# Residual split of weight chunks 3 to 13 moved from load, copy and subtract to casting and accumulating GpSimd DMAs

A Trainium2 kernel in raw Bass, reviewed for correctness before it was run.

## The reference

~~~python
import numpy as np
import jax
import jax.numpy as jnp
def _softmax(x, axis=-1):
    return jax.nn.softmax(x, axis=axis)
def _gelu(x):
    return jax.nn.gelu(x, approximate=True)
def _silu(x):
    return jax.nn.silu(x)
def _sigmoid(x):
    return jax.nn.sigmoid(x)
def _layernorm(x, axis=-1, eps=1e-05):
    m = jnp.mean(x, axis=axis, keepdims=True)
    v = jnp.var(x, axis=axis, keepdims=True)
    return (x - m) / jnp.sqrt(v + eps)
def _scatter_add(tgt, idx, src, axis=0):
    return tgt.at[idx].add(src)
def _segment_sum(src, seg, n):
    return jax.ops.segment_sum(src, seg, n)
kernel_name = 'mk_seq_preln_d1_jaxref_r8_ccb9d7'
def setup_inputs(seed: int=0):
    np.random.seed(seed)
    _w = jnp.asarray
    def _L0_attn_setup():
        import jax, jax.numpy as jnp
        import numpy as np
        B, S, D = (2, 512, 256)
        H, HKV, DH = (16, 4, 128)
        CHUNK = 64
        GROUPS = H // HKV
        def _alibi_slopes(n_heads):
            i = jnp.arange(1, n_heads + 1, dtype=jnp.float32)
            return jnp.exp2(-8.0 * i / n_heads)
        def _rope(x):
            s, d = (x.shape[2], x.shape[3])
            inv_freq = 1.0 / 10000.0 ** (jnp.arange(0, d, 2, dtype=jnp.float32) / d)
            freqs = jnp.arange(s, dtype=jnp.float32)[:, None] * inv_freq[None, :]
            cos = jnp.concatenate([jnp.cos(freqs), jnp.cos(freqs)], axis=-1)
            sin = jnp.concatenate([jnp.sin(freqs), jnp.sin(freqs)], axis=-1)
            x1, x2 = (x[..., :d // 2], x[..., d // 2:])
            rot = jnp.concatenate([-x2, x1], axis=-1)
            return x * cos[None, None] + rot * sin[None, None]
        def _lightning_attn(q, k, v):
            b, h, s, dh = q.shape
            nc = s // CHUNK
            lam = _alibi_slopes(h)
            r = jnp.arange(CHUNK, dtype=jnp.float32)
            diff = r[:, None] - r[None, :]
            diag = jnp.where(diff >= 0, jnp.exp(-lam[:, None, None] * diff), 0.0)
            q_dec = jnp.exp(-lam[:, None] * (r + 1.0))
            k_dec = jnp.exp(-lam[:, None] * (CHUNK - 1.0 - r))
            blk = jnp.exp(-lam * CHUNK)
            qc = q.reshape(b, h, nc, CHUNK, dh).transpose(2, 0, 1, 3, 4)
            kc = k.reshape(b, h, nc, CHUNK, dh).transpose(2, 0, 1, 3, 4)
            vc = v.reshape(b, h, nc, CHUNK, dh).transpose(2, 0, 1, 3, 4)
            def step(kv, inp):
                qi, ki, vi = inp
                scores = jnp.einsum('bhid,bhjd->bhij', qi, ki) * diag[None]
                o_intra = jnp.einsum('bhij,bhje->bhie', scores, vi)
                o_inter = jnp.einsum('bhid,bhde->bhie', qi * q_dec[None, :, :, None], kv)
                kv = blk[None, :, None, None] * kv + jnp.einsum('bhjd,bhje->bhde', ki * k_dec[None, :, :, None], vi)
                return (kv, o_intra + o_inter)
            kv0 = jnp.zeros((b, h, dh, dh), q.dtype)
            _, o = jax.lax.scan(step, kv0, (qc, kc, vc))
            return o.transpose(1, 2, 0, 3, 4).reshape(b, h, s, dh)
        key = jax.random.key(seed)
        ks = jax.random.split(key, 5)
        sc = 0.02
        return {'x': jax.random.normal(ks[0], (B, S, D), jnp.float32), 'wq': jax.random.normal(ks[1], (H * DH, D), jnp.float32) * sc, 'wk': jax.random.normal(ks[2], (HKV * DH, D), jnp.float32) * sc, 'wv': jax.random.normal(ks[3], (HKV * DH, D), jnp.float32) * sc, 'wo': jax.random.normal(ks[4], (D, H * DH), jnp.float32) * sc}
    _L0_attn_in = _L0_attn_setup()
    def _L0_ffn_setup():
        import jax, jax.numpy as jnp
        import numpy as np
        B, S, D, H = (4, 256, 256, 1024)
        def fwht(x):
            orig_shape = x.shape
            n = orig_shape[-1]
            x = x.reshape(-1, n)
            h = 1
            while h < n:
                xb = x.reshape(-1, n // (2 * h), 2, h)
                a = xb[:, :, 0, :]
                b = xb[:, :, 1, :]
                x = jnp.stack([a + b, a - b], axis=2).reshape(-1, n)
                h *= 2
            scale = jnp.asarray(1.0 / np.sqrt(n), dtype=x.dtype)
            return (x * scale).reshape(orig_shape)
        key = jax.random.key(seed)
        kx, k1, k2, k3 = jax.random.split(key, 4)
        x = jax.random.normal(kx, (B, S, D), dtype=jnp.float32)
        W1 = jax.random.normal(k1, (H, D), dtype=jnp.float32) * (1.0 / np.sqrt(D))
        W2 = jax.random.normal(k2, (D, H), dtype=jnp.float32) * (1.0 / np.sqrt(H))
        W3 = jax.random.normal(k3, (H, D), dtype=jnp.float32) * (1.0 / np.sqrt(D))
        return {'x': x, 'W1': W1, 'W2': W2, 'W3': W3}
    _L0_ffn_in = _L0_ffn_setup()
    _d = {'L0_attn_x': _L0_attn_in['x'], 'L0_attn_wq': _L0_attn_in['wq'], 'L0_attn_wk': _L0_attn_in['wk'], 'L0_attn_wv': _L0_attn_in['wv'], 'L0_attn_wo': _L0_attn_in['wo'], 'L0_ffn_W1': _L0_ffn_in['W1'], 'L0_ffn_W2': _L0_ffn_in['W2'], 'L0_ffn_W3': _L0_ffn_in['W3']}
    _x0 = _d['L0_attn_x']
    _d['L0_attn_x'] = jax.random.normal(jax.random.fold_in(jax.random.key(seed), 1), (4, 256, 256), dtype=_x0.dtype)
    del _x0
    return _d
def reference(L0_attn_x, L0_attn_wq, L0_attn_wk, L0_attn_wv, L0_attn_wo, L0_ffn_W1, L0_ffn_W2, L0_ffn_W3):
    def _L0_attn_ref(x, wq, wk, wv, wo):
        import jax, jax.numpy as jnp
        import numpy as np
        B, S, D = (2, 512, 256)
        H, HKV, DH = (16, 4, 128)
        CHUNK = 64
        GROUPS = H // HKV
        def _alibi_slopes(n_heads):
            i = jnp.arange(1, n_heads + 1, dtype=jnp.float32)
            return jnp.exp2(-8.0 * i / n_heads)
        def _rope(x):
            s, d = (x.shape[2], x.shape[3])
            inv_freq = 1.0 / 10000.0 ** (jnp.arange(0, d, 2, dtype=jnp.float32) / d)
            freqs = jnp.arange(s, dtype=jnp.float32)[:, None] * inv_freq[None, :]
            cos = jnp.concatenate([jnp.cos(freqs), jnp.cos(freqs)], axis=-1)
            sin = jnp.concatenate([jnp.sin(freqs), jnp.sin(freqs)], axis=-1)
            x1, x2 = (x[..., :d // 2], x[..., d // 2:])
            rot = jnp.concatenate([-x2, x1], axis=-1)
            return x * cos[None, None] + rot * sin[None, None]
        def _lightning_attn(q, k, v):
            b, h, s, dh = q.shape
            nc = s // CHUNK
            lam = _alibi_slopes(h)
            r = jnp.arange(CHUNK, dtype=jnp.float32)
            diff = r[:, None] - r[None, :]
            diag = jnp.where(diff >= 0, jnp.exp(-lam[:, None, None] * diff), 0.0)
            q_dec = jnp.exp(-lam[:, None] * (r + 1.0))
            k_dec = jnp.exp(-lam[:, None] * (CHUNK - 1.0 - r))
            blk = jnp.exp(-lam * CHUNK)
            qc = q.reshape(b, h, nc, CHUNK, dh).transpose(2, 0, 1, 3, 4)
            kc = k.reshape(b, h, nc, CHUNK, dh).transpose(2, 0, 1, 3, 4)
            vc = v.reshape(b, h, nc, CHUNK, dh).transpose(2, 0, 1, 3, 4)
            def step(kv, inp):
                qi, ki, vi = inp
                scores = jnp.einsum('bhid,bhjd->bhij', qi, ki) * diag[None]
                o_intra = jnp.einsum('bhij,bhje->bhie', scores, vi)
                o_inter = jnp.einsum('bhid,bhde->bhie', qi * q_dec[None, :, :, None], kv)
                kv = blk[None, :, None, None] * kv + jnp.einsum('bhjd,bhje->bhde', ki * k_dec[None, :, :, None], vi)
                return (kv, o_intra + o_inter)
            kv0 = jnp.zeros((b, h, dh, dh), q.dtype)
            _, o = jax.lax.scan(step, kv0, (qc, kc, vc))
            return o.transpose(1, 2, 0, 3, 4).reshape(b, h, s, dh)
        b, s, _ = x.shape
        q = jnp.einsum('bsd,ed->bse', x, wq).reshape(b, s, H, DH).transpose(0, 2, 1, 3)
        k = jnp.einsum('bsd,ed->bse', x, wk).reshape(b, s, HKV, DH).transpose(0, 2, 1, 3)
        v = jnp.einsum('bsd,ed->bse', x, wv).reshape(b, s, HKV, DH).transpose(0, 2, 1, 3)
        q = _rope(q)
        k = _rope(k)
        k = jnp.repeat(k, GROUPS, axis=1)
        v = jnp.repeat(v, GROUPS, axis=1)
        o = _lightning_attn(q, k, v)
        o = o.transpose(0, 2, 1, 3).reshape(b, s, H * DH)
        return jnp.einsum('bse,de->bsd', o, wo)
    def _L0_ffn_ref(x, W1, W2, W3):
        import jax, jax.numpy as jnp
        import numpy as np
        B, S, D, H = (4, 256, 256, 1024)
        def fwht(x):
            orig_shape = x.shape
            n = orig_shape[-1]
            x = x.reshape(-1, n)
            h = 1
            while h < n:
                xb = x.reshape(-1, n // (2 * h), 2, h)
                a = xb[:, :, 0, :]
                b = xb[:, :, 1, :]
                x = jnp.stack([a + b, a - b], axis=2).reshape(-1, n)
                h *= 2
            scale = jnp.asarray(1.0 / np.sqrt(n), dtype=x.dtype)
            return (x * scale).reshape(orig_shape)
        up_gate = jnp.einsum('bsd,hd->bsh', x, W1)
        up_lin = jnp.einsum('bsd,hd->bsh', x, W3)
        hidden = jax.nn.silu(up_gate) * up_lin
        hidden = fwht(hidden)
        out = jnp.einsum('bsh,dh->bsd', hidden, W2)
        return out
    x = L0_attn_x
    x = x + _L0_attn_ref(_layernorm(x, axis=-1), L0_attn_wq, L0_attn_wk, L0_attn_wv, L0_attn_wo)
    x = x + _L0_ffn_ref(_layernorm(x, axis=-1), L0_ffn_W1, L0_ffn_W2, L0_ffn_W3)
    return x
_drawn_inputs = setup_inputs
def setup_inputs(seed=0):
    import zlib
    import numpy as np
    out = dict(_drawn_inputs(seed))
    spreads = {}
    factors = {}
    for name, (base, spread) in spreads.items():
        noise = np.random.default_rng([zlib.crc32(name.encode()), seed]).standard_normal(out[name].shape)
        drawn = base * np.exp(spread * noise) if base else spread * noise
        out[name] = jnp.asarray(drawn.astype(out[name].dtype))
    for name, factor in factors.items():
        out[name] = (out[name] * factor).astype(out[name].dtype)
    return out
~~~

## The kernel before

This version passed the check below.

Parts that the change does not touch are left out, as marked.

~~~python
from contextlib import ExitStack
import numpy as np
import concourse.bass as bass
from concourse import mybir
F32 = mybir.dt.float32
F32R = mybir.dt.float32r
ALU = mybir.AluOpType
ACT = mybir.ActivationFunctionType
P = 128
D = 256
KD = D // P
SEQ = 256
NSEQ = 4
HALVES = 2
TOK = NSEQ * SEQ // HALVES
BH = TOK // SEQ
TT = TOK // P
HEADS = 16
KVH = 4
PAIRS = HEADS // 2
PPG = PAIRS // KVH
HID = 1024
HT = HID // P
EPS = 1e-5
UNITS = HALVES * PAIRS
CH = 1024
AT_K, AT_V, AT_Q, AT_O = 0, CH, 2 * CH, 6 * CH
W_COLS = 10 * CH
AT_W2 = AT_K
AT_FF = AT_Q
CHUNKS = [("wv", 0, AT_V), ("wq", 0, AT_Q), ("wk", 0, AT_K), ("wq", 1, AT_Q + CH), ("wo", 0, AT_O),
          ("wq", 2, AT_Q + 2 * CH), ("wo", 1, AT_O + CH), ("wq", 3, AT_Q + 3 * CH), ("wo", 2, AT_O + 2 * CH),
          ("wo", 3, AT_O + 3 * CH),
          ("w1", 0, AT_FF), ("w3", 0, AT_FF + CH), ("w1", 1, AT_FF + 2 * CH), ("w3", 1, AT_FF + 3 * CH),
          ("w2", 0, AT_W2), ("w2", 1, AT_W2 + CH)]
CHUNK_NO = {(w, i): n for n, (w, i, _) in enumerate(CHUNKS)}
SLOTS = 3
FIRST_CHUNKS = 5
FIRST = ((2, 0, D), (1, 0, D), (1, D, 2 * D))
FIRST_OF = {n: at for n, _, at in FIRST}
WARM_FIRST, WARM_NEXT = 13, 1
LOW_ON_DVE = (0, 3, 5, 7)
START = [("X", 0, k) for k in range(KD)] + [("K", 0, 0), ("Q", 0, 0), ("Q", 0, 1), ("V", 0, 0), ("V", 0, 1), ("V", 0, 2), ("V", 0, 3), ("Q", 0, 2), ("Q", 0, 3)]
def queries(u):
    c, p = divmod(u + 2, PAIRS)
    return [("Q", c, 2 * p), ("Q", c, 2 * p + 1)] if u + 2 < UNITS else []
def key(u):
    c, p = divmod(u + 2, PAIRS)
    return [("K", c, p // PPG)] if u + 2 < UNITS and p % PPG == 0 else []
def values(u):
    return [("V", 1, t) for t in range(TT)] if u == PAIRS else []
def turned(u):
    c, p = divmod(u, PAIRS)
    return [("X", c + 1, k) for k in range(KD)] if p == PAIRS - 3 else []
def unit_chunk(u):
    if u < PAIRS:
        return FIRST_CHUNKS + u if FIRST_CHUNKS + u < CHUNK_NO[("w1", 0)] else None
    return {9: CHUNK_NO[("w1", 0)], 11: CHUNK_NO[("w3", 0)],
            12: CHUNK_NO[("w1", 1)], 13: CHUNK_NO[("w3", 1)]}.get(u)
LIN = START + [i for u in range(UNITS) for i in values(u)[:2] + queries(u) + values(u)[2:] + key(u) + turned(u)]
LIN_NO = {item: n for n, item in enumerate(LIN)}
ROPE = [i for i in LIN if i[0] in "KQ"]
ROPE_NO = {item: n for n, item in enumerate(ROPE)}
V_NO = {item: n for n, item in enumerate(i for i in LIN if i[0] == "V")}
X_NO = {item: n for n, item in enumerate(i for i in LIN if i[0] == "X")}
SUM_ON_DVE = (0, 1, 2, 3)
ROPE_LOW_ON_DVE = (0, 1, 2, 3)
S_FIRST0, S_SECOND, S_FIRST1 = range(3)
S_OF_SEQ = (S_FIRST0, S_FIRST1)
W2_TILES = 4
FIRST_UNIT = 4
def build(nc, x, wk, wv, wq, wo, w1, w3, w2, cos, sin, decay, ident, hadamard, out):
    dram = {"wk": wk, "wv": wv, "wq": wq, "wo": wo, "w1": w1, "w3": w3, "w2": w2}
    with ExitStack() as ctx:
        def sb(name, shape, dt=F32):
            return ctx.enter_context(nc.sbuf_tensor(name, shape, dt))
        def sem(name):
            return ctx.enter_context(nc.semaphore(name))
        w_hi = sb("w_hi", [P, W_COLS], F32R)
        w_lo = sb("w_lo", [P, W_COLS], F32R)
        w_raw = sb("w_raw", [P, SLOTS, CH])
        x_sb = sb("x_sb", [P, HALVES * TT, D])
        xn = sb("xn", [P, TT, D])
# ... lines 84 to 108 left out
        bank = [ctx.enter_context(nc.psum_tensor(f"bank{i}", [P, 512], F32)) for i in range(8)]
# ... lines 110 to 121 left out
        xn_flat = xn[:, :, :].rearrange("p t d -> p (t d)")
        x_loaded = [sem(f"x_loaded{i}") for i in range(NSEQ)]
        ident_loaded, tables_loaded = sem("ident_loaded"), sem("tables_loaded")
        first_loaded = [sem(f"first_loaded{i}") for i in range(len(FIRST))]
        first_hi, first_lo = sem("first_hi"), sem("first_lo")
        decay_loaded = [sem(f"decay_loaded{i}") for i in range(4)]
        had_loaded = sem("had_loaded")
        w_loaded = [sem(f"w_loaded{s}") for s in range(SLOTS)]
        stored, zeroed = sem("stored"), sem("zeroed")
        w_hi_done, had_done = sem("w_hi_done"), sem("had_done")
        w_lo_dve, w_lo_pool = sem("w_lo_dve"), sem("w_lo_pool")
        stats_done, mv_done, eps_done = sem("stats_done"), sem("mv_done"), sem("eps_done")
        half_set, rstd_done = sem("half_set"), sem("rstd_done")
        xn_dve, xn_act = sem("xn_dve"), sem("xn_act")
        shift_done = sem("shift_done")
        lin_full, lin_free = sem("lin_full"), sem("lin_free")
        x_hi_done, v_hi_done = sem("x_hi_done"), sem("v_hi_done")
        swapped, rope_parts = sem("swapped"), sem("rope_parts")
        rope_sum_dve, rope_sum_pool = sem("rope_sum_dve"), sem("rope_sum_pool")
        rope_lo_dve, rope_lo_pool = sem("rope_lo_dve"), sem("rope_lo_pool")
        rope_hi = sem("rope_hi")
        s_full, mask_done, p_hi_done = sem("s_full"), sem("mask_done"), sem("p_hi_done")
        p_lo_done = sem("p_lo_done")
        o_full, o_hi_done, o_lo_done = sem("o_full"), sem("o_hi_done"), sem("o_lo_done")
        y_full, x2_done = sem("y_full"), sem("x2_done")
        up_full, silu_done, hid_done = sem("up_full"), sem("silu_done"), sem("hid_done")
        hid_hi_done, hid_lo_done = sem("hid_hi_done"), sem("hid_lo_done")
        fly_done, w2_hi_done, w2_lo_done = sem("fly_done"), sem("w2_hi_done"), sem("w2_lo_done")
        t_full, t_hi_done, t_free = sem("t_full"), sem("t_hi_done"), sem("t_free")
        down_full, out_done = sem("down_full"), sem("out_done")
        block = ctx.enter_context(nc.Block())
        def wait_low_weights(engine, n):
            on_dve = sum(m <= n for m in LOW_ON_DVE)
            if n in LOW_ON_DVE:
                engine.wait_ge(w_lo_dve, on_dve)
            else:
                engine.wait_ge(w_lo_pool, n + 1 - on_dve)
        def wait_rope_sum(engine, r):
            on_dve = sum(m <= r for m in SUM_ON_DVE)
            if r in SUM_ON_DVE:
                engine.wait_ge(rope_sum_dve, on_dve)
            else:
                engine.wait_ge(rope_sum_pool, r + 1 - on_dve)
        def wait_rope_low(engine, r):
            on_dve = sum(m <= r for m in ROPE_LOW_ON_DVE)
            if r in ROPE_LOW_ON_DVE:
                engine.wait_ge(rope_lo_dve, on_dve)
            else:
                engine.wait_ge(rope_lo_pool, r + 1 - on_dve)
        def lin_bank(n):
            return bank[n] if n < len(bank) else bank[n % 2]
        def rope_dst(item):
            kind, _, n = item
# ... lines 175 to 179 left out
        def w2_tile(w, h):
            return w[:, AT_W2:AT_W2 + 2 * CH].rearrange("p (c a d) -> p c a d", c=2, a=HT)[:, :, h, :]
        @block.sync
        def _(sp):
            def load_first(i):
                n, a, b = FIRST[i]
                w, j, _ = CHUNKS[n]
                sp.dma_start(w_raw[:, n % SLOTS, a:b], dram[w][j][:, a:b]).then_inc(first_loaded[i], 16)
            def load_chunk(n):
                if n >= SLOTS:
                    wait_low_weights(sp, n - SLOTS)
                w, i, _ = CHUNKS[n]
                a = FIRST_OF.get(n, 0)
                sp.dma_start(w_raw[:, n % SLOTS, a:], dram[w][i][:, a:]).then_inc(w_loaded[n % SLOTS], 16)
            def load_x(i):
                sp.dma_start(x_sb[:, 2 * i:2 * i + 2, :], x[i]).then_inc(x_loaded[i], 16)
            def load_decay(i):
                sp.dma_start(decay_sb[:, 4 * i:4 * i + 4, :], decay[i]).then_inc(decay_loaded[i], 16)
            load_x(0)
            load_first(0)
            load_first(1)
            load_first(2)
            load_chunk(0)
            load_chunk(1)
            sp.dma_start(cos_sb[:], cos).then_inc(tables_loaded, 16)
            sp.dma_start(sin_sb[:], sin).then_inc(tables_loaded, 16)
            load_chunk(2)
            sp.wait_ge(first_lo, len(FIRST))
            load_chunk(3)
            load_decay(0)
            load_chunk(4)
            load_decay(1)
            load_x(2)
            load_x(3)
            load_chunk(5)
            load_decay(2)
            load_decay(3)
            sp.dma_start(had_raw[:], hadamard).then_inc(had_loaded, 16)
            for n in range(6, len(CHUNKS)):
                load_chunk(n)
            for n in (0, 1, 2, 3, 4, 6):
                sp.wait_ge(out_done, n + 1)
                sp.dma_start(out[n], x_sb[:, n, :]).then_inc(stored, 16)
            sp.wait_ge(stored, 16 * HALVES * TT)
        @block.tensor
        def _(pe):
            def product(o, a_hi, a_lo, b_hi, b_lo, first, last, shared=False):
                pe.matmul(o, a_hi, b_hi, start=first, stop=False, skip_group_check=shared)
                pe.matmul(o, a_hi, b_lo, start=False, stop=False, skip_group_check=shared)
                return pe.matmul(o, a_lo, b_hi, start=False, stop=last, skip_group_check=shared)
            def lin_wait(item):
                n = LIN_NO[item]
                if n >= len(bank):
                    pe.wait_ge(lin_free, (n - 2 if n >= len(bank) + 2 else n - len(bank)) + 1)
                return lin_bank(n)
            def transpose_norm(dst, full, i, k):
# ... lines 236 to 242 left out
            def turn_first(b):
                o = lin_bank(LIN_NO[("X", 0, b)])
                for t in (2 * b, 2 * b + 1):
                    if t == 3:
# ... lines 247 to 249 left out
                    for k in range(KD):
                        at = k * SEQ + t % 2 * P
                        last = pe.transpose(o[:, at:at + P], xn[:, t, k * P:(k + 1) * P], ident_sb[:])
                last.then_inc(lin_full, 1)
            def warm(times):
                for _ in range(times):
                    pe.matmul(bank[7][:], o_hi[:, 0, 0, 0:P], o_hi[:, 0, :, :], start=True, stop=True)
            def turn(i, k):
                transpose_norm(lin_wait(("X", i, k)), lin_full, i, k)
            def project(item):
                kind, c, h = item
# ... lines 261 to 264 left out
                else:
                    wait_low_weights(pe, CHUNK_NO[chunk])
                at = (AT_K if kind == "K" else AT_Q) + h * KD * P
                for k in range(KD):
                    pe.wait_ge(lin_free, LIN_NO[("X", c, k)] + 1)
                    a = slice(at + k * P, at + (k + 1) * P)
                    last = product(o[:], w_hi[:, a], w_lo[:, a], xt_hi[:, k, :], xt_lo[:, k, :],
                                   k == 0, k == KD - 1)
                last.then_inc(lin_full, 1)
            def project_part(item, b):
                kind, c, h = item
# ... lines 276 to 284 left out
                for k in range(KD):
                    pe.wait_ge(lin_free, LIN_NO[("X", 0, b)] + 1)
                    a = slice(at + k * P, at + (k + 1) * P)
                    last = pe.matmul(o[:, i], w_hi[:, a], xt_lo[:, k, i], start=False, stop=k == KD - 1)
                if b:
                    last.then_inc(lin_full, 1)
            def project_values(c, t):
                o = lin_wait(("V", c, t))
                pe.wait_ge(lin_free, LIN_NO[("X", c, KD - 1)] + 1)
                wait_low_weights(pe, CHUNK_NO[("wv", 0)])
                for k in range(KD):
                    a, b = slice(t * P, (t + 1) * P), slice(AT_V + k * 512, AT_V + (k + 1) * 512)
                    last = product(o[:], xt_hi[:, k, a], xt_lo[:, k, a], w_hi[:, b], w_lo[:, b],
                                   k == 0, k == KD - 1)
                last.then_inc(lin_full, 1)
            def scores(u, s):
                c, p = divmod(u, PAIRS)
# ... lines 302 to 320 left out
            def attend(u, b):
                c, p = divmod(u, PAIRS)
                g = p // PPG
                pe.wait_ge(p_lo_done, 3 * u + (S_FIRST1 if b else S_SECOND) + 1)
                pe.wait_ge(lin_free, LIN_NO[("V", c, 2 * b + 1)] + 1)
                if 2 * u + b:
                    pe.wait_ge(o_lo_done, 2 * u + b)
# ... lines 328 to 334 left out
            def project_out(u, b):
                c, p = divmod(u, PAIRS)
                pe.wait_ge(o_lo_done, 2 * u + b + 1)
                wait_low_weights(pe, CHUNK_NO[("wo", p // 2)])
                if c and p == 0:
                    pe.wait_ge(x2_done, BH * (c - 1) + b + 1)
# ... lines 341 to 349 left out
            def up(c, h):
                n = c * HT + h
                wait_low_weights(pe, CHUNK_NO[("w3", h // 4)])
                if n == 0:
                    pe.wait_ge(lin_free, len(LIN))
                if n == 1:
                    pe.wait_ge(p_lo_done, 3 * UNITS - 1)
# ... lines 357 to 367 left out
            def transform(m):
# ... lines 369 to 376 left out
                pe.matmul(t_bank[m % 2][:], had[:], w2_part(w_hi, m), start=True, stop=False)
                pe.matmul(t_bank[m % 2][:], had[:], w2_part(w_lo, m), start=False, stop=True).then_inc(t_full, 1)
            def down(c, h, tiles):
                pe.wait_ge(hid_lo_done, c * HT + h + 1)
# ... lines 381 to 451 left out
            attend(3, 0)
            for u in range(FIRST_UNIT, UNITS + 1):
                if u < UNITS:
                    scores(u, S_FIRST0)
# ... lines 456 to 495 left out
        def _(act):
            def high_first(i):
                n, a, b = FIRST[i]
                at = CHUNKS[n][2]
                act.wait_ge(first_loaded[i], 16)
                act.activation(w_hi[:, at + a:at + b], w_raw[:, n % SLOTS, a:b], ACT.Copy).then_inc(first_hi, 1)
            def high_weights(n):
                _, _, at = CHUNKS[n]
                a = FIRST_OF.get(n, 0)
                act.wait_ge(w_loaded[n % SLOTS], 16 * (n // SLOTS + 1))
                if n >= CHUNK_NO[("w1", 0)]:
                    i = (at - AT_Q) // CH
                    act.wait_ge(lin_full, LIN_NO[("Q", 1, 4 * i + 3)] + 1)
                act.activation(w_hi[:, at + a:at + CH], w_raw[:, n % SLOTS, a:], ACT.Copy).then_inc(w_hi_done, 1)
            def high_x(i, k):
                n = LIN_NO[("X", i, k)]
                act.wait_ge(lin_full, n + 1)
                act.activation(xt_hi[:, k, :], lin_bank(n)[:], ACT.Copy).then_inc(x_hi_done, 1)
            def high_x_first(b):
                n = LIN_NO[("X", 0, b)]
                act.wait_ge(lin_full, n + 1)
                act.activation(xt_hi[:, :, b * SEQ:(b + 1) * SEQ], lin_bank(n)[:].rearrange("p (k t) -> p k t", k=KD),
                               ACT.Copy).then_inc(x_hi_done, 1)
            def norm_apply(i, tiles):
                half = i % HALVES
                act.wait_ge(shift_done, i + 1)
                if i:
                    act.wait_ge(lin_full, LIN_NO[("X", i - 1, KD - 1)] + 1)
                for t in tiles:
                    act.activation(xn[:, t, :], x_sb[:, half * TT + t, :], ACT.Identity, bias=shift[:, t:t + 1],
                                   scale=rstd[:, t:t + 1]).then_inc(xn_act, 1)
            def high_v(c, t):
                n = LIN_NO[("V", c, t)]
                act.wait_ge(lin_full, n + 1)
                act.activation(v_hi[:, t, :, :].rearrange("p g e -> p (g e)"), lin_bank(n)[:],
                               ACT.Copy).then_inc(v_hi_done, 1)
            def swap(item):
                n, r = LIN_NO[item], ROPE_NO[item]
                act.wait_ge(lin_full, n + 1)
                if r >= 2:
                    wait_rope_sum(act, r - 2)
                h = P // 2
                act.activation(rope_b[0:h, r % 2, :], lin_bank(n)[h:P], ACT.Copy)
                act.activation(rope_b[h:P, r % 2, :], lin_bank(n)[0:h], ACT.Copy).then_inc(swapped, 1)
            def high_rope(item):
                r = ROPE_NO[item]
                wait_rope_sum(act, r)
                act.activation(rope_dst(item)[0], qk[:, r % 2, :], ACT.Copy).then_inc(rope_hi, 1)
            def high_p(u, s):
                n = 3 * u + s
                act.wait_ge(mask_done, n + 1)
                if u:
                    act.wait_ge(o_full, 2 * u - (s == S_FIRST0))
                act.activation(p_hi[:, s, :], s_bank[s][:], ACT.Copy).then_inc(p_hi_done, 1)
            def high_o(u, b):
                act.wait_ge(o_full, 2 * u + b + 1)
                act.activation(o_hi[:, b, :, :].rearrange("p h t -> p (h t)"), o_bank[:],
                               ACT.Copy).then_inc(o_hi_done, 1)
            def silu(n):
                act.wait_ge(up_full, n + 1)
# ... lines 556 to 558 left out
            def high_hid(n):
                act.wait_ge(hid_done, n + 1)
                if n < 4:
                    act.wait_ge(o_full, 2 * UNITS - 1 + n // 2)
                act.activation(hid_hi[:, n % HT, :], rope_b[:, n % 2, :], ACT.Copy).then_inc(hid_hi_done, 1)
            def high_w2(dc):
                _, _, at = CHUNKS[CHUNK_NO[("w2", dc)]]
                act.wait_ge(fly_done, 3 * (dc + 1))
                act.activation(w_hi[:, at:at + CH], xn_flat, ACT.Copy).then_inc(w2_hi_done, 1)
            def high_t(m):
                act.wait_ge(t_full, m + 1)
                dst = w2_part(w_hi, m) if m < W2_TILES else xt_hi[:, m - W2_TILES, :]
                act.activation(dst, t_bank[m % 2][:], ACT.Copy).then_inc(t_hi_done, 1)
            def fill(*lists):
                for items in lists:
                    for item in items:
                        if item[0] == "X":
                            high_x(*item[1:])
                        elif item[0] == "V":
                            high_v(*item[1:])
                        else:
# ... lines 580 to 587 left out
            high_x_first(1)
            high_weights(0)
            high_weights(1)
            swap(("K", 0, 0))
            swap(("Q", 0, 0))
            high_rope(("K", 0, 0))
            swap(("Q", 0, 1))
            high_v(0, 0)
            high_v(0, 1)
            high_rope(("Q", 0, 0))
            high_v(0, 2)
            high_rope(("Q", 0, 1))
            high_v(0, 3)
            high_weights(2)
            swap(("Q", 0, 2))
            high_weights(3)
            high_weights(4)
            swap(("Q", 0, 3))
            high_rope(("Q", 0, 2))
            high_p(0, S_FIRST0)
            high_p(0, S_SECOND)
            swap(("Q", 0, 4))
            high_rope(("Q", 0, 3))
            swap(("Q", 0, 5))
            high_o(0, 0)
            high_p(0, S_FIRST1)
            high_weights(5)
            high_weights(6)
            high_rope(("Q", 0, 4))
            swap(("K", 0, 1))
            high_o(0, 1)
            high_p(1, S_FIRST0)
            high_rope(("Q", 0, 5))
            swap(("Q", 0, 6))
            high_p(1, S_SECOND)
            high_weights(7)
            high_rope(("K", 0, 1))
            swap(("Q", 0, 7))
            high_p(1, S_FIRST1)
            high_o(1, 0)
            high_rope(("Q", 0, 6))
            high_p(2, S_FIRST0)
            high_p(2, S_SECOND)
            high_o(1, 1)
            swap(("Q", 0, 8))
            high_rope(("Q", 0, 7))
            swap(("Q", 0, 9))
            high_p(2, S_FIRST1)
            high_o(2, 0)
            high_weights(8)
            high_rope(("Q", 0, 8))
            swap(("K", 0, 2))
            high_o(2, 1)
            high_p(3, S_FIRST0)
            high_rope(("Q", 0, 9))
            high_p(3, S_SECOND)
            high_rope(("K", 0, 2))
            swap(("Q", 0, 10))
            swap(("Q", 0, 11))
            high_o(3, 0)
            high_p(3, S_FIRST1)
            for u in range(FIRST_UNIT, UNITS):
# ... lines 650 to 661 left out
                    high_rope(item)
                fill(queries(u)[1:])
                high_p(u, S_FIRST1)
                if u in (UNITS - 2, UNITS - 1):
                    silu(u - UNITS + 2)
                fill(values(u)[2:3])
                high_o(u, 0)
                fill(values(u)[3:])
                if unit_chunk(u) is not None:
                    high_weights(unit_chunk(u))
                if u % PAIRS == 4:
                    norm_apply(u // PAIRS + 1, range(TT))
            high_hid(0)
            high_hid(1)
            high_w2(0)
            silu(2)
            high_o(UNITS - 1, 1)
            high_hid(2)
            act.wait_ge(had_loaded, 16)
            act.activation(had[:], had_raw[:], ACT.Copy).then_inc(had_done, 1)
            silu(3)
            high_hid(3)
# ... lines 684 to 700 left out
        def _(pool):
            def inverse_deviation(n, t):
                pool.wait_ge(eps_done, n + 1)
                pool.tensor_tensor(rstd[:, t], var_eps[:, t], minus_half[:, t], ALU.pow).then_inc(rstd_done, 1)
            def rope_add(item):
                r = ROPE_NO[item]
                pool.wait_ge(rope_parts, r + 1)
                if r >= 2:
                    wait_rope_low(pool, r - 2)
                pool.tensor_tensor(qk[:, r % 2, :], rope_a[:, r % 2, :], rope_b[:, r % 2, :],
                                   ALU.add).then_inc(rope_sum_pool, 1)
            def low_rope(item):
                r = ROPE_NO[item]
                hi, lo = rope_dst(item)
                pool.wait_ge(rope_hi, r + 1)
                pool.tensor_tensor(lo, qk[:, r % 2, :], hi.bitcast(F32), ALU.subtract).then_inc(rope_lo_pool, 1)
            def low_weights(n):
                _, _, at = CHUNKS[n]
                a = FIRST_OF.get(n, 0)
                pool.wait_ge(w_hi_done, n + 1)
                pool.tensor_tensor(w_lo[:, at + a:at + CH], w_raw[:, n % SLOTS, a:],
                                   w_hi[:, at + a:at + CH].bitcast(F32), ALU.subtract).then_inc(w_lo_pool, 1)
            def butterfly(dc, step):
                n = CHUNK_NO[("w2", dc)]
                if step:
                    pool.wait_ge(fly_done, 3 * dc + step)
                else:
                    pool.wait_ge(w_loaded[n % SLOTS], 16 * (n // SLOTS + 1))
                    if dc:
                        pool.wait_ge(w2_lo_done, dc)
                    else:
                        pool.wait_ge(lin_full, LIN_NO[("X", 2, KD - 1)] + 1)
                src, dst = w_raw[:, n % SLOTS, :], xn_flat
                if step == 1:
                    src, dst = dst, src
                s, d = (a.rearrange("p (m two r) -> p m two r", m=1 << step, two=2) for a in (src, dst))
                pool.tensor_tensor(d[:, :, 0, :], s[:, :, 0, :], s[:, :, 1, :], ALU.add)
                pool.tensor_tensor(d[:, :, 1, :], s[:, :, 0, :], s[:, :, 1, :], ALU.subtract).then_inc(fly_done, 1)
            pool.memset(minus_half[:], -0.5).then_inc(half_set, 1)
            pool.memset(o_hi[:, 0, :, :].bitcast(F32), 0.0).then_inc(zeroed, 1)
            pool.wait_ge(half_set, 1)
            inverse_deviation(0, slice(0, 2))
            inverse_deviation(1, slice(2, TT))
            low_weights(1)
            low_weights(2)
            rope_add(("Q", 0, 3))
            low_weights(4)
            low_rope(("Q", 0, 3))
            rope_add(("Q", 0, 4))
            rope_add(("Q", 0, 5))
            low_rope(("Q", 0, 4))
            rope_add(("K", 0, 1))
            low_rope(("Q", 0, 5))
            low_rope(("K", 0, 1))
            rope_add(("Q", 0, 6))
            low_weights(6)
            rope_add(("Q", 0, 7))
            low_rope(("Q", 0, 6))
            low_rope(("Q", 0, 7))
            rope_add(("Q", 0, 8))
            rope_add(("Q", 0, 9))
            low_rope(("Q", 0, 8))
            rope_add(("K", 0, 2))
            low_rope(("Q", 0, 9))
            low_rope(("K", 0, 2))
            inverse_deviation(2, slice(0, TT))
            rope_add(("Q", 0, 10))
            rope_add(("Q", 0, 11))
            low_weights(8)
            for u in range(FIRST_UNIT, UNITS):
                if u:
                    before = queries(u - 1)
                    for item in before[:1]:
                        low_rope(item)
                    if u % PAIRS == 3:
                        inverse_deviation(u // PAIRS + 2, slice(0, TT))
                    for item in key(u - 1):
                        rope_add(item)
                    for item in before[1:] + key(u - 1):
                        low_rope(item)
                for item in queries(u):
                    rope_add(item)
                if unit_chunk(u) is not None and unit_chunk(u) not in LOW_ON_DVE:
                    low_weights(unit_chunk(u))
                if u >= UNITS - 2:
                    for step in range(3):
                        butterfly(u - UNITS + 2, step)
            inverse_deviation(4, slice(0, TT))
        @block.vector
        def _(dve):
            def tile_stats(i, t):
                half = i % HALVES
                if i >= HALVES:
# ... lines 794 to 802 left out
            def add_eps(i, t):
                dve.wait_ge(mv_done, TT * i + t.stop)
                dve.tensor_scalar(var_eps[:, t], mean_var[:, t, 1], EPS, None, ALU.add).then_inc(eps_done, 1)
            def norm_variance(i):
                for t in range(TT):
# ... lines 808 to 815 left out
            def norm_apply(i, tiles):
                half = i % HALVES
                dve.wait_ge(rstd_done, i + 2 if i or tiles[0] >= 2 else 1)
                if i:
                    dve.wait_ge(lin_full, LIN_NO[("X", i - 1, KD - 1)] + 1)
                if i == 3:
                    dve.wait_ge(w2_lo_done, 2)
# ... lines 823 to 825 left out
            def low_first(i):
                n, a, b = FIRST[i]
                at = CHUNKS[n][2]
                dve.wait_ge(first_hi, i + 1)
                dve.tensor_tensor(w_lo[:, at + a:at + b], w_raw[:, n % SLOTS, a:b],
                                  w_hi[:, at + a:at + b].bitcast(F32), ALU.subtract).then_inc(first_lo, 1)
            def low_weights(n):
                _, _, at = CHUNKS[n]
                dve.wait_ge(w_hi_done, n + 1)
                dve.tensor_tensor(w_lo[:, at:at + CH], w_raw[:, n % SLOTS, :], w_hi[:, at:at + CH].bitcast(F32),
                                  ALU.subtract).then_inc(w_lo_dve, 1)
            def low_x(i, k):
# ... lines 838 to 863 left out
            def rope_add(item):
# ... lines 865 to 868 left out
                dve.tensor_tensor(qk[:, r % 2, :], rope_a[:, r % 2, :], rope_b[:, r % 2, :],
                                  ALU.add).then_inc(rope_sum_dve, 1)
            def low_rope(item):
                r = ROPE_NO[item]
# ... lines 873 to 897 left out
            def add_attention(c, b):
                dve.wait_ge(y_full, BH * c + b + 1)
                tiles = x_sb[:, c * TT + 2 * b:c * TT + 2 * b + 2, :]
                dve.tensor_tensor(tiles, y_bank[b][:].rearrange("p (t d) -> p t d", t=2), tiles,
                                  ALU.add).then_inc(x2_done, 1)
            def hidden(n):
                dve.wait_ge(silu_done, n + 1)
# ... lines 905 to 917 left out
            def low_t(m):
                dve.wait_ge(t_hi_done, m + 1)
                if m < W2_TILES:
                    dst, hi = w2_part(w_lo, m), w2_part(w_hi, m)
                else:
                    dst, hi = xt_lo[:, m - W2_TILES, :], xt_hi[:, m - W2_TILES, :]
                dve.tensor_tensor(dst, t_bank[m % 2][:], hi.bitcast(F32), ALU.subtract).then_inc(t_free, 1)
            def finish(n):
                dve.wait_ge(down_full, n + 1)
                dve.tensor_tensor(x_sb[:, n, :], down_bank[n % TT][:, 0:D], x_sb[:, n, :],
                                  ALU.add).then_inc(out_done, 1)
            def fill(*lists):
                for items in lists:
                    for item in items:
                        if item[0] == "X":
                            low_x(*item[1:])
                        elif item[0] == "V":
                            low_v(*item[1:])
                        else:
# ... lines 937 to 955 left out
            low_first(2)
            low_weights(0)
            dve.wait_ge(tables_loaded, 32)
            rotate(("K", 0, 0))
# ... lines 960 to 964 left out
            low_v(0, 0)
            rope_add(("Q", 0, 1))
            low_rope(("Q", 0, 0))
            low_v(0, 1)
            low_rope(("Q", 0, 1))
            low_v(0, 2)
            low_v(0, 3)
            mask(0, S_FIRST0)
            rotate(("Q", 0, 2))
            low_weights(3)
            rope_add(("Q", 0, 2))
            rotate(("Q", 0, 3))
            low_rope(("Q", 0, 2))
            mask(0, S_SECOND)
            mask(0, S_FIRST1)
            low_p(0, S_FIRST0)
            low_p(0, S_SECOND)
            tile_stats(1, 0)
            rotate(("Q", 0, 4))
            tile_mean(1, 0)
            low_o(0, 0)
            low_p(0, S_FIRST1)
            rotate(("Q", 0, 5))
            low_weights(5)
            mask(1, S_FIRST0)
            rotate(("K", 0, 1))
            low_o(0, 1)
            tile_stats(1, 1)
            mask(1, S_SECOND)
            mask(1, S_FIRST1)
            tile_stats(1, 2)
            low_p(1, S_FIRST0)
            tile_mean(1, 1)
# ... lines 998 to 1007 left out
            low_p(2, S_SECOND)
            low_o(1, 1)
            rotate(("Q", 0, 8))
            tile_stats(1, 3)
            rotate(("Q", 0, 9))
            low_p(2, S_FIRST1)
            low_o(2, 0)
            mask(3, S_FIRST0)
            rotate(("K", 0, 2))
            low_weights(7)
            mask(3, S_SECOND)
            low_p(3, S_FIRST0)
            low_o(2, 1)
            low_p(3, S_SECOND)
            mask(3, S_FIRST1)
            tile_mean(1, 3)
            rotate(("Q", 0, 10))
            add_eps(1, slice(0, TT))
            rotate(("Q", 0, 11))
# ... lines 1027 to 1029 left out
            for u in range(FIRST_UNIT, UNITS):
# ... lines 1031 to 1041 left out
                fill(values(u)[1:2] + queries(u))
                if u in (UNITS - 2, UNITS - 1):
                    hidden(u - UNITS + 2)
                fill(values(u)[2:3])
                low_o(u, 0)
                low_p(u, S_FIRST1)
                if u == PAIRS:
                    add_attention(0, 0)
                fill(values(u)[3:])
                if unit_chunk(u) in LOW_ON_DVE:
                    low_weights(unit_chunk(u))
                i, p = u // PAIRS + 1, u % PAIRS
                for t in ((0,), (1, 2), (3,))[p] if p < 3 else ():
                    tile_stats(i, t)
                if p == 2:
                    norm_variance(i)
                if p == 3:
                    norm_shift(i, slice(0, TT))
            low_hid(0)
            low_hid(1)
# ... lines 1062 to 1095 left out
def tables():
    f = np.float32
    inv_freq = f(1.0) / f(10000.0) ** (np.arange(0, P, 2, dtype=f) / f(P))
    angle = (np.arange(SEQ, dtype=f)[None, :] * inv_freq[:, None]).astype(f).astype(np.float64)
    cos = np.concatenate([np.cos(angle)] * 2).astype(f)
    sin = np.concatenate([-np.sin(angle), np.sin(angle)]).astype(f)
    lam = np.exp2(f(-8.0) * np.arange(1, HEADS + 1, dtype=f) / f(HEADS)).astype(np.float64)
    lag = np.arange(SEQ)[None, :] - np.arange(P)[:, None]
    decay = np.where(lag[:, None, :] >= 0, np.exp(-lam[None, :, None] * np.maximum(lag, 0)[:, None, :]), 0.0)
    decay = decay.astype(f).reshape(P, 4, 4, SEQ).transpose(1, 0, 2, 3)
    signs = np.array([[-1.0 if bin(i & j).count("1") % 2 else 1.0 for j in range(P)] for i in range(P)])
    return {"cos": cos, "sin": sin, "decay": decay, "ident": np.eye(P, dtype=f),
            "hadamard": (signs / np.sqrt(HID)).astype(f)}
def layouts(x, wq, wk, wv, wo, w1, w2, w3):
    def stationary(w):
        r = w.reshape(-1, 4, P, KD, P).transpose(0, 4, 1, 3, 2)
# ... lines 1112 to 1122 left out
def kernel(L0_attn_x, L0_attn_wq, L0_attn_wk, L0_attn_wv, L0_attn_wo, L0_ffn_W1, L0_ffn_W2, L0_ffn_W3):
# ... lines 1124 to 1130 left out
    for name, a in laid.items():
        a = np.ascontiguousarray(a)
        arrays[f"in_{name}"] = a
        args[name] = nc.dram_tensor(f"in_{name}", a.shape, mybir.dt.from_np(a.dtype), kind="ExternalInput").ap()
    out = nc.dram_tensor("out", (HALVES * TT, P, D), F32, kind="ExternalOutput").ap()
# ... lines 1136 to 1139 left out
~~~

## The change

The low half of each later weight chunk is produced by DMA, so DVE and GpSimd no longer spend a full-width subtract on it. A GpSimd DMA casts the weights from DRAM straight into `w_hi`, ScalarE writes `w_lo = -w_hi`, and a second GpSimd DMA adds the same DRAM weights to `w_lo`, leaving the residual. The staging slots in `w_raw` are then needed only for chunks 0 to 2 and the two `w2` chunks. Each of chunks 3 to 13 gets its own cast and add semaphore.

~~~diff
--- before.py
+++ after.py
@@ -38,9 +38,10 @@
 FIRST_CHUNKS = 5
 FIRST = ((2, 0, D), (1, 0, D), (1, D, 2 * D))
 FIRST_OF = {n: at for n, _, at in FIRST}
 WARM_FIRST, WARM_NEXT = 13, 1
-LOW_ON_DVE = (0, 3, 5, 7)
+LOW_ON_DVE = (0,)
+ADDED = range(3, 14)
 START = [("X", 0, k) for k in range(KD)] + [("K", 0, 0), ("Q", 0, 0), ("Q", 0, 1), ("V", 0, 0), ("V", 0, 1), ("V", 0, 2), ("V", 0, 3), ("Q", 0, 2), ("Q", 0, 3)]
 def queries(u):
     c, p = divmod(u + 2, PAIRS)
     return [("Q", c, 2 * p), ("Q", c, 2 * p + 1)] if u + 2 < UNITS else []
@@ -128,8 +129,11 @@
         had_loaded = sem("had_loaded")
         w_loaded = [sem(f"w_loaded{s}") for s in range(SLOTS)]
         stored, zeroed = sem("stored"), sem("zeroed")
         w_hi_done, had_done = sem("w_hi_done"), sem("had_done")
+        w_minus = sem("w_minus")
+        w_added = {n: sem(f"w_added{n}") for n in ADDED}
+        w_cast = {n: sem(f"w_cast{n}") for n in ADDED}
         w_lo_dve, w_lo_pool = sem("w_lo_dve"), sem("w_lo_pool")
         stats_done, mv_done, eps_done = sem("stats_done"), sem("mv_done"), sem("eps_done")
         half_set, rstd_done = sem("half_set"), sem("rstd_done")
         xn_dve, xn_act = sem("xn_dve"), sem("xn_act")
@@ -151,9 +155,11 @@
         down_full, out_done = sem("down_full"), sem("out_done")
         block = ctx.enter_context(nc.Block())
         def wait_low_weights(engine, n):
             on_dve = sum(m <= n for m in LOW_ON_DVE)
-            if n in LOW_ON_DVE:
+            if n in ADDED:
+                engine.wait_ge(w_added[n], 16)
+            elif n in LOW_ON_DVE:
                 engine.wait_ge(w_lo_dve, on_dve)
             else:
                 engine.wait_ge(w_lo_pool, n + 1 - on_dve)
         def wait_rope_sum(engine, r):
@@ -186,9 +192,9 @@
                 w, j, _ = CHUNKS[n]
                 sp.dma_start(w_raw[:, n % SLOTS, a:b], dram[w][j][:, a:b]).then_inc(first_loaded[i], 16)
             def load_chunk(n):
                 if n >= SLOTS:
-                    wait_low_weights(sp, n - SLOTS)
+                    wait_low_weights(sp, n % SLOTS)
                 w, i, _ = CHUNKS[n]
                 a = FIRST_OF.get(n, 0)
                 sp.dma_start(w_raw[:, n % SLOTS, a:], dram[w][i][:, a:]).then_inc(w_loaded[n % SLOTS], 16)
             def load_x(i):
@@ -203,20 +209,17 @@
             load_chunk(1)
             sp.dma_start(cos_sb[:], cos).then_inc(tables_loaded, 16)
             sp.dma_start(sin_sb[:], sin).then_inc(tables_loaded, 16)
             load_chunk(2)
+            load_decay(0)
             sp.wait_ge(first_lo, len(FIRST))
-            load_chunk(3)
-            load_decay(0)
-            load_chunk(4)
             load_decay(1)
             load_x(2)
             load_x(3)
-            load_chunk(5)
             load_decay(2)
             load_decay(3)
             sp.dma_start(had_raw[:], hadamard).then_inc(had_loaded, 16)
-            for n in range(6, len(CHUNKS)):
+            for n in range(ADDED.stop, len(CHUNKS)):
                 load_chunk(n)
             for n in (0, 1, 2, 3, 4, 6):
                 sp.wait_ge(out_done, n + 1)
                 sp.dma_start(out[n], x_sb[:, n, :]).then_inc(stored, 16)
@@ -501,13 +504,15 @@
                 act.activation(w_hi[:, at + a:at + b], w_raw[:, n % SLOTS, a:b], ACT.Copy).then_inc(first_hi, 1)
             def high_weights(n):
                 _, _, at = CHUNKS[n]
                 a = FIRST_OF.get(n, 0)
-                act.wait_ge(w_loaded[n % SLOTS], 16 * (n // SLOTS + 1))
-                if n >= CHUNK_NO[("w1", 0)]:
-                    i = (at - AT_Q) // CH
-                    act.wait_ge(lin_full, LIN_NO[("Q", 1, 4 * i + 3)] + 1)
+                act.wait_ge(w_loaded[n % SLOTS], 16)
                 act.activation(w_hi[:, at + a:at + CH], w_raw[:, n % SLOTS, a:], ACT.Copy).then_inc(w_hi_done, 1)
+            def minus_high(n):
+                _, _, at = CHUNKS[n]
+                act.wait_ge(w_cast[n], 16)
+                act.activation(w_lo[:, at:at + CH], w_hi[:, at:at + CH].bitcast(F32), ACT.Copy,
+                               scale=-1.0).then_inc(w_minus, 1)
             def high_x(i, k):
                 n = LIN_NO[("X", i, k)]
                 act.wait_ge(lin_full, n + 1)
                 act.activation(xt_hi[:, k, :], lin_bank(n)[:], ACT.Copy).then_inc(x_hi_done, 1)
@@ -595,14 +600,14 @@
             high_v(0, 0)
             high_v(0, 1)
             high_rope(("Q", 0, 0))
             high_v(0, 2)
+            minus_high(3)
             high_rope(("Q", 0, 1))
             high_v(0, 3)
             high_weights(2)
             swap(("Q", 0, 2))
-            high_weights(3)
-            high_weights(4)
+            minus_high(4)
             swap(("Q", 0, 3))
             high_rope(("Q", 0, 2))
             high_p(0, S_FIRST0)
             high_p(0, S_SECOND)
@@ -610,18 +615,18 @@
             high_rope(("Q", 0, 3))
             swap(("Q", 0, 5))
             high_o(0, 0)
             high_p(0, S_FIRST1)
-            high_weights(5)
-            high_weights(6)
+            minus_high(5)
+            minus_high(6)
             high_rope(("Q", 0, 4))
             swap(("K", 0, 1))
             high_o(0, 1)
             high_p(1, S_FIRST0)
             high_rope(("Q", 0, 5))
             swap(("Q", 0, 6))
             high_p(1, S_SECOND)
-            high_weights(7)
+            minus_high(7)
             high_rope(("K", 0, 1))
             swap(("Q", 0, 7))
             high_p(1, S_FIRST1)
             high_o(1, 0)
@@ -633,9 +638,9 @@
             high_rope(("Q", 0, 7))
             swap(("Q", 0, 9))
             high_p(2, S_FIRST1)
             high_o(2, 0)
-            high_weights(8)
+            minus_high(8)
             high_rope(("Q", 0, 8))
             swap(("K", 0, 2))
             high_o(2, 1)
             high_p(3, S_FIRST0)
@@ -667,9 +672,9 @@
                 fill(values(u)[2:3])
                 high_o(u, 0)
                 fill(values(u)[3:])
                 if unit_chunk(u) is not None:
-                    high_weights(unit_chunk(u))
+                    minus_high(unit_chunk(u))
                 if u % PAIRS == 4:
                     norm_apply(u // PAIRS + 1, range(TT))
             high_hid(0)
             high_hid(1)
@@ -719,14 +724,24 @@
                 a = FIRST_OF.get(n, 0)
                 pool.wait_ge(w_hi_done, n + 1)
                 pool.tensor_tensor(w_lo[:, at + a:at + CH], w_raw[:, n % SLOTS, a:],
                                    w_hi[:, at + a:at + CH].bitcast(F32), ALU.subtract).then_inc(w_lo_pool, 1)
+            def cast_weights(n):
+                w, j, at = CHUNKS[n]
+                if n >= CHUNK_NO[("w1", 0)]:
+                    i = (at - AT_Q) // CH
+                    pool.wait_ge(lin_full, LIN_NO[("Q", 1, 4 * i + 3)] + 1)
+                pool.dma_start(w_hi[:, at:at + CH], dram[w][j]).then_inc(w_cast[n], 16)
+            def add_weights(n):
+                w, j, at = CHUNKS[n]
+                pool.wait_ge(w_minus, n - ADDED.start + 1)
+                pool.dma_start(w_lo[:, at:at + CH], dram[w][j], accum_op=ALU.add).then_inc(w_added[n], 16)
             def butterfly(dc, step):
                 n = CHUNK_NO[("w2", dc)]
                 if step:
                     pool.wait_ge(fly_done, 3 * dc + step)
                 else:
-                    pool.wait_ge(w_loaded[n % SLOTS], 16 * (n // SLOTS + 1))
+                    pool.wait_ge(w_loaded[n % SLOTS], 32)
                     if dc:
                         pool.wait_ge(w2_lo_done, dc)
                     else:
                         pool.wait_ge(lin_full, LIN_NO[("X", 2, KD - 1)] + 1)
@@ -741,33 +756,43 @@
             pool.wait_ge(half_set, 1)
             inverse_deviation(0, slice(0, 2))
             inverse_deviation(1, slice(2, TT))
             low_weights(1)
+            cast_weights(3)
+            cast_weights(4)
+            cast_weights(5)
             low_weights(2)
+            add_weights(3)
+            add_weights(4)
+            cast_weights(6)
             rope_add(("Q", 0, 3))
-            low_weights(4)
             low_rope(("Q", 0, 3))
+            add_weights(5)
             rope_add(("Q", 0, 4))
             rope_add(("Q", 0, 5))
             low_rope(("Q", 0, 4))
             rope_add(("K", 0, 1))
             low_rope(("Q", 0, 5))
             low_rope(("K", 0, 1))
             rope_add(("Q", 0, 6))
-            low_weights(6)
+            add_weights(6)
+            cast_weights(7)
             rope_add(("Q", 0, 7))
             low_rope(("Q", 0, 6))
             low_rope(("Q", 0, 7))
             rope_add(("Q", 0, 8))
+            add_weights(7)
+            cast_weights(8)
             rope_add(("Q", 0, 9))
             low_rope(("Q", 0, 8))
             rope_add(("K", 0, 2))
             low_rope(("Q", 0, 9))
             low_rope(("K", 0, 2))
             inverse_deviation(2, slice(0, TT))
             rope_add(("Q", 0, 10))
             rope_add(("Q", 0, 11))
-            low_weights(8)
+            add_weights(8)
+            cast_weights(9)
             for u in range(FIRST_UNIT, UNITS):
                 if u:
                     before = queries(u - 1)
                     for item in before[:1]:
@@ -779,10 +804,12 @@
                     for item in before[1:] + key(u - 1):
                         low_rope(item)
                 for item in queries(u):
                     rope_add(item)
-                if unit_chunk(u) is not None and unit_chunk(u) not in LOW_ON_DVE:
-                    low_weights(unit_chunk(u))
+                if unit_chunk(u - 1) is not None and u > FIRST_UNIT:
+                    add_weights(unit_chunk(u - 1))
+                if unit_chunk(u) is not None and u > FIRST_UNIT:
+                    cast_weights(unit_chunk(u))
                 if u >= UNITS - 2:
                     for step in range(3):
                         butterfly(u - UNITS + 2, step)
             inverse_deviation(4, slice(0, TT))
@@ -970,9 +997,8 @@
             low_v(0, 2)
             low_v(0, 3)
             mask(0, S_FIRST0)
             rotate(("Q", 0, 2))
-            low_weights(3)
             rope_add(("Q", 0, 2))
             rotate(("Q", 0, 3))
             low_rope(("Q", 0, 2))
             mask(0, S_SECOND)
@@ -984,9 +1010,8 @@
             tile_mean(1, 0)
             low_o(0, 0)
             low_p(0, S_FIRST1)
             rotate(("Q", 0, 5))
-            low_weights(5)
             mask(1, S_FIRST0)
             rotate(("K", 0, 1))
             low_o(0, 1)
             tile_stats(1, 1)
@@ -1013,9 +1038,8 @@
             low_p(2, S_FIRST1)
             low_o(2, 0)
             mask(3, S_FIRST0)
             rotate(("K", 0, 2))
-            low_weights(7)
             mask(3, S_SECOND)
             low_p(3, S_FIRST0)
             low_o(2, 1)
             low_p(3, S_SECOND)
@@ -1047,10 +1071,8 @@
                 low_p(u, S_FIRST1)
                 if u == PAIRS:
                     add_attention(0, 0)
                 fill(values(u)[3:])
-                if unit_chunk(u) in LOW_ON_DVE:
-                    low_weights(unit_chunk(u))
                 i, p = u // PAIRS + 1, u % PAIRS
                 for t in ((0,), (1, 2), (3,))[p] if p < 3 else ():
                     tile_stats(i, t)
                 if p == 2:
~~~

## The check

The check is the build for the chip, then a run in the instruction-level simulator with its race detector on. The run must end, and the outputs must be finite and agree with the reference within bounds. The ways it can end:

A. it passes
B. a data race: two accesses to the same memory (SBUF, PSUM or DRAM) that nothing orders, a PSUM bank conflict among them
C. a semaphore race: a wait that different increments can meet, or an increment or clear that is not ordered with a wait and can change what the wait sees
D. deadlock or hang: instructions wait on each other for ever, whether the build finds the cycle, the simulator stops, or the run times out
E. NaN or inf turns up in an output or on the way
F. wrong values: finite, but they differ from the reference by more than the check allows
G. a read of memory that was never written or still holds another tile's data, or an access out of bounds
H. the build refuses the kernel: no space, an operand or instruction that the hardware rules do not allow, or a check of the builder such as low-precision accumulation
I. the chip stops the program with an error

## The review, before the run

**Highest risk: the new ScalarE-to-GpSimd wait.** Before, ScalarE's `high_weights(n)` waited for an SP load. Now `minus_high(n)` runs `act.wait_ge(w_cast[n], 16)`, and that increment comes from a DMA that GpSimd issues inside its own in-order stream. GpSimd in turn waits for ScalarE in `low_rope` through `pool.wait_ge(rope_hi, r + 1)`. Every cast must therefore be issued ahead of any `low_rope` whose `high_rope` follows the matching `minus_high`.

Rope numbers from `LIN`: K(0,0)=0, Q(0,0)=1, Q(0,1)=2, Q(0,2)=3, Q(0,3)=4. Unit 0 then gives Q(0,4)=5, Q(0,5)=6 and K(0,1)=7, since `key(0)` has p=2.

- **Chunks 3, 4, 5:** the casts follow `low_weights(1)`, which needs only `w_hi_done >= 2`. ScalarE supplies that before `minus_high(3)`. Safe.
- **Chunk 6:** the cast follows `add_weights(4)`, which needs `w_minus >= 2`. ScalarE reaches that without the cast of 6. Safe.
- **Chunk 7:** GpSimd runs `low_rope(("K", 0, 1))`, `rope_add(("Q", 0, 6))`, `add_weights(6)`, `cast_weights(7)`. The first waits for `rope_hi >= 8`. ScalarE runs `high_p(1, S_SECOND)`, `minus_high(7)`, `high_rope(("K", 0, 1))`. Before `minus_high(7)` it has done `high_rope` for K00, Q00, Q01, Q02, Q03, Q04 and Q05, so `rope_hi` is 7. The eighth increment comes from the line after `minus_high(7)`.

So ScalarE waits for `w_cast[7]`, whose DMA GpSimd has not issued. GpSimd waits for `rope_hi` to reach 8, which ScalarE has not produced. K(0,1) is rope 7, outside `ROPE_LOW_ON_DVE = (0, 1, 2, 3)`, so no other engine does that low half. `rope_hi` has no other producer. The cycle closes and does not depend on timing. The old `high_weights(7)` had no such edge, because SP loaded chunk 7 after the low half of chunk 4.

- **Chunk 8:** GpSimd needs `high_rope` up to Q(0,7), which precedes `minus_high(8)`. Safe.
- **Chunk 9:** `high_rope(("K", 0, 2))` precedes the loop. Safe.
- **Chunks 10 to 13:** casts are issued at u = 9, 11, 12, 13 after `rope_add` of the unit's queries. The visible ScalarE order has `high_rope` and the swaps before `minus_high`, so no second cycle shows.

**Semaphore counts.** `minus_high` runs in order 3 to 13, matching `w_minus >= n - ADDED.start + 1`. Adds run for 3 to 8 in the prelude, then 9 at u=5 and 10, 11, 12, 13 at u=10, 12, 13, 14. Each `w_added` and `w_cast` semaphore gets one increment of 16, so DMAs in flight never share a count.

**Slots.** `w_raw` holds only chunks 0, 1 and 2 until chunks 14 (slot 2) and 15 (slot 0). SP waits with `wait_low_weights(sp, n % SLOTS)`, which is `w_lo_pool >= 2` and `w_lo_dve >= 1`. `butterfly` waits for 32, the second load of the slot. Safe.

**Overwrites of `AT_FF`.** `cast_weights` keeps the `lin_full` wait for Q(1, 4i+3), so PE has finished with the query weights. `minus_high` follows through `w_cast`. Safe.

**Accumulating DMA.** The add starts after `w_minus`, and PE reads only after a wait for `w_added[n] >= 16`, except that for a `w1` chunk `up` waits for the `w_added` of the `w3` chunk added after it. No other access to those bytes overlaps.

**Engine and dtype rules.** The Trainium skill's page "DMA: Bandwidth & Descriptors" ties casting and accumulating DMAs to the GpSimd queue, and a float32r destination counts as a cast. Both DMAs are on that queue. Some build risk remains for accumulating float32 into a float32r tile.

**Numerics.** `-w_hi + w` is the same residual as before, up to float32r rounding of `w_lo`.

The place that deserves least trust is `minus_high(7)` directly ahead of `high_rope(("K", 0, 1))`.

Chances: A 3%, B 2%, C 1%, D 86%, E 0.5%, F 1%, G 0.5%, H 5%, I 1%.

Forecast: D

## The result

The version deadlocked.

~~~text
DeadlockException: Deadlock detected!
simulate(): machine quiescent with 9 timeline(s) still parked — deadlock:
  core 0 I-2258: parked on SemWait { wait: SyncWait { sync_type: semaphore, id: 139, ant_name: Some("w_cast7"), wait_mode: sem_ge_imm, wait_value: Some(16), wait_reg: None }, receive_overhead_ns: 8 }
  core 0 I-2260: parked on DeviceAcquire { device: Engine { engine: Activation, component: WAIT_STAGE }, role: OTHER, parts: DeviceParts { mask: 65535, mode: 0 } }
  core 0 I-2262: parked on DeviceAcquire { device: Engine { engine: Activation, component: WAIT_STAGE }, role: OTHER, parts: DeviceParts { mask: 65535, mode: 0 } }
  core 0 I-2824: parked on SemWait { wait: SyncWait { sync_type: semaphore, id: 166, ant_name: Some("rope_hi"), wait_mode: sem_ge_imm, wait_value: Some(8), wait_reg: None }, receive_overhead_ns: 35 }
  core 0 I-2826: parked on DeviceAcquire { device: Engine { engine: Pool, component: WAIT_STAGE }, role: OTHER, parts: DeviceParts { mask: 65535, mode: 0 } }
  core 0 I-3186: parked on SemWait { wait: SyncWait { sync_type: semaphore, id: 169, ant_name: Some("p_hi_done"), wait_mode: sem_ge_imm, wait_value: Some(6), wait_reg: None }, receive_overhead_ns: 7 }
  core 0 I-3188: parked on DeviceAcquire { device: Engine { engine: DVE, component: WAIT_STAGE }, role: OTHER, parts: DeviceParts { mask: 65535, mode: 0 } }
  core 0 I-366: parked on SemWait { wait: SyncWait { sync_type: semaphore, id: 165, ant_name: Some("rope_lo_pool"), wait_mode: sem_ge_imm, wait_value: Some(4), wait_reg: None }, receive_overhead_ns: 12 }
  core 0 I-74: parked on SemWait { wait: SyncWait { sync_type: semaphore, id: 188, ant_name: Some("out_done"), wait_mode: sem_ge_imm, wait_value: Some(1), wait_reg: None }, receive_overhead_ns: 0 }
  Core 0: PL waits for ACT, ACT waits for PL.
  Core 0: PL is stuck at I-2824 (TensorTensor, kernel.py:721): rope_hi (Sem166) is 7 and must be >= 8. ACT I-2260 (Activation, kernel.py:548) would add 1, but comes 1 instruction after I-2258, where ACT is stuck; 32 more instructions would add to it.
  Core 0: ACT is stuck at I-2258 (Activation, kernel.py:513): w_cast7 (Sem139) is 0 and must be >= 16. PL I-2830 (DMACopy, kernel.py:733) would add 16, but comes 4 instructions after I-2824, where PL is stuck.
  Core 0: PE is stuck at I-366 (EventSemaphore, just before kernel.py:230): rope_lo_pool (Sem165) is 3 and must be >= 4. PL I-2824 (TensorTensor, kernel.py:721) would add 1, but PL is stuck at it; 32 more instructions would add to it.
[cut]
~~~

## The repair

A later version passed the same check. Against the failing version:

~~~diff
--- before.py
+++ after.py
@@ -765,23 +765,23 @@
             add_weights(4)
             cast_weights(6)
             rope_add(("Q", 0, 3))
             low_rope(("Q", 0, 3))
             add_weights(5)
             rope_add(("Q", 0, 4))
             rope_add(("Q", 0, 5))
             low_rope(("Q", 0, 4))
             rope_add(("K", 0, 1))
+            cast_weights(7)
             low_rope(("Q", 0, 5))
             low_rope(("K", 0, 1))
             rope_add(("Q", 0, 6))
             add_weights(6)
-            cast_weights(7)
             rope_add(("Q", 0, 7))
             low_rope(("Q", 0, 6))
             low_rope(("Q", 0, 7))
             rope_add(("Q", 0, 8))
             add_weights(7)
             cast_weights(8)
             rope_add(("Q", 0, 9))
             low_rope(("Q", 0, 8))
             rope_add(("K", 0, 2))
~~~

## Which parts matter

Each of these was run through the same check:

- only the part of the repair at lines 774 to 774 (from `low_rope(("Q", 0, 5))`) of the failing version: passed the check
- only the part of the repair at lines 778 to 778 (from `cast_weights(7)`) of the failing version: deadlocked, as before

## Why

**Fault.** ScalarE and GpSimd each wait for something the other issues only after its own stuck line. Rope numbers follow `LIN`: K(0,0)=0, Q(0,0)=1, Q(0,1)=2, Q(0,2)=3, Q(0,3)=4, Q(0,4)=5, Q(0,5)=6, K(0,1)=7.

ScalarE's order, by code:
- `high_rope(("Q", 0, 5))`, the seventh increment of `rope_hi`
- `swap(("Q", 0, 6))`
- `high_p(1, S_SECOND)`
- `minus_high(7)`, which begins with `act.wait_ge(w_cast[n], 16)`
- `high_rope(("K", 0, 1))`, the eighth increment of `rope_hi`

GpSimd's order, by code:
- `low_rope(("Q", 0, 5))`, which needs `rope_hi >= 7`
- `low_rope(("K", 0, 1))`, which needs `rope_hi >= 8` through `pool.wait_ge(rope_hi, r + 1)`
- `rope_add(("Q", 0, 6))`
- `add_weights(6)`
- `cast_weights(7)`, the only place that increments `w_cast[7]`

ScalarE stops at `minus_high(7)` with `rope_hi` at 7. GpSimd stops at `low_rope(("K", 0, 1))`, before it issues the cast. Neither can move, whatever the timing. The tool gives the same numbers: "rope_hi (Sem166) is 7 and must be >= 8" and "w_cast7 (Sem139) is 0 and must be >= 16". It puts the missing increments one instruction behind ScalarE's stuck point and four behind GpSimd's.

The other parked waits come from this cycle:
- PE needs `rope_lo_pool >= 4`. The first three increments are Q(0,3), Q(0,4) and Q(0,5). The fourth is the stuck K(0,1).
- DVE needs `p_hi_done >= 6`. The sixth `high_p`, `high_p(1, S_FIRST1)`, stands after `minus_high(7)`.
- The wait for `out_done >= 1` is SP's, for the final outputs.

In the old version `high_weights(7)` waited for a load that SP issued, so it had no edge back into GpSimd's later code. Moving the producer of the chunk into GpSimd's in-order stream made that edge.

**Repair.** The curing line is the new `cast_weights(7)` between `rope_add(("K", 0, 1))` and `low_rope(("Q", 0, 5))`. What the GpSimd lines ahead of it need from ScalarE precedes `minus_high(7)`, such as `high_rope(("Q", 0, 4))` for `low_rope(("Q", 0, 4))`, and `swap(("K", 0, 1))` on the way to `rope_add(("K", 0, 1))`. The cast is therefore issued, ScalarE passes `minus_high(7)`, and the eighth `rope_hi` arrives. The cycle is removed, not hidden.

The runs of the parts agree. The insertion alone passed. The deletion alone deadlocked, since it takes away the only cast of chunk 7. Deleting the old call is no part of the cure; it removes a second copy of the same data once the insertion is in.

**Not settled.** With the insertion alone, chunk 7 is cast into `w_hi` twice, and no wait names the second cast's completion. That version passed, but nothing shown says whether PE's reads of `w_hi` are ordered against that second write on a chip. A place between the two `low_rope` calls should also break the cycle, since `low_rope(("Q", 0, 5))` needs only the seventh increment; not run.

## On a chip

The chip would hang as well; this was not run. The skill page "PSUM — Partial Sum Buffer" gives the ScalarE and GpSimdE queues as strict FIFO, so by the code neither engine can reach the line that would release the other. The Trainium skill's "Debugging Trainium Hangs" lists unsatisfiable semaphore waits as a cause of hangs.

## The review in hindsight

The review was right. The step that decided it was to treat `act.wait_ge(w_cast[n], 16)` as a new edge from ScalarE into GpSimd's own program order, and then to test each chunk for a `low_rope` ahead of its cast whose `high_rope` stood behind its `minus_high`. Counting gave `rope_hi` 7 against a need of 8 at `low_rope(("K", 0, 1))`, the numbers the tool printed.

It also closed the escape by noting that rope 7 is outside `ROPE_LOW_ON_DVE`. It cleared the other chunks singly or in groups, and the repaired version, which moves only the cast of chunk 7, passed. The build risk it left open, an accumulating DMA into a float32r tile, did not show in that passing version. For chunks 10 to 13 it leaned on the visible order only, and said so.

## What to carry to other kernels

When a load or cast moves from one issuing engine to another, list what that engine waits for ahead of the issue, because a DMA behind a blocked instruction is not issued until that instruction gets through. For each consumer of the DMA, check that no increment the issuing engine needs ahead of the issue lies behind the consumer's wait in the consumer's own order. Count the shared semaphore on both sides in code order; a deficit of one, as with 7 against 8 here, is enough for a deadlock at any timing.
